# Four-layer board network: three masked attention layers and a gated graph layer

A Trainium2 kernel in raw Bass, and a series of changes to it. Each change is traced through the code, then its result is given.

The kernel carries groups of 256 tokens (four boards of 64) through three attention layers and one gated graph layer, with two slots in flight. A setup phase loads the raw matrices into `RAWM`, forms fused weights and bias rows on the tensor engine, and splits each weight into a high and a low float32r part. Its scratch views share memory with buffers of the main phase, such as `XN` and `HT`. PE, ACT, the vector engine and Pool then walk the same list `STEPS` through `passes`, which interleaves slot 1 behind slot 0 by a lag and a merge table from `ORDER`. Explicit semaphores, mainly one set per slot and a `setup` set, order all engines; the targets of the slot sets come from `Counts`.

## The inputs

The reference program's inputs, by name, type and shape:

~~~text
x: float32 [128, 64, 256]
adj: bool [128, 64, 64]
L0_gnn_Wq: float32 [256, 256]
L0_gnn_bq: float32 [256]
L0_gnn_Wk: float32 [256, 256]
L0_gnn_bk: float32 [256]
L0_gnn_Wv: float32 [256, 256]
L0_gnn_bv: float32 [256]
L0_gnn_Wo: float32 [256, 256]
L0_gnn_bo: float32 [256]
L1_gnn_Wq: float32 [256, 256]
L1_gnn_Wk: float32 [256, 256]
L1_gnn_Wv: float32 [256, 256]
L1_gnn_Wo: float32 [256, 256]
L1_gnn_bo: float32 [256]
L2_gnn_W: float32 [4, 256, 256]
L2_gnn_bW: float32 [4, 256]
L2_gnn_attn: float32 [4, 256, 256]
L2_gnn_A_w: float32 [256, 1024]
L2_gnn_fc_w: float32 [256, 256]
L2_gnn_g1_w: float32 [256, 256]
L2_gnn_g2_w: float32 [256, 256]
L2_gnn_gbias: float32 [256]
L3_gnn_Wq: float32 [256, 256]
L3_gnn_Wk: float32 [256, 256]
L3_gnn_Wv: float32 [256, 256]
L3_gnn_Wo: float32 [256, 256]
L3_gnn_bo: float32 [256]
~~~

## The kernel

This version passes the check below. Parts that the changes do not touch are left out, as marked.

~~~python
from contextlib import ExitStack
import concourse.bass as bass
import numpy as np
from concourse import mybir
F32 = mybir.dt.float32
F32R = mybir.dt.float32r
BF16 = mybir.dt.bfloat16
U8 = mybir.dt.uint8
ALU = mybir.AluOpType
ACT = mybir.ActivationFunctionType
AX_X = mybir.AxisListType.X
P = 128
SQ = 64
D = 256
DC = D // P
NB = 4
TOK = NB * SQ
TT = TOK // P
H2 = 4
L2 = 3
LO = 32
RW = P - LO + H2
SLOTS = 2
EPS = 1e-5
MASKED = -1e30
ATT = [dict(layer=0, heads=8, mats=0), dict(layer=1, heads=4, mats=4), dict(layer=3, heads=4, mats=8)]
HEADS_AT = [((0, 4), (1, 5), (3, 2), (6, 7)), ((0, 1), (3, 2)), ((0, 1), (3, 2))]
# ... lines 28 to 30 left out
SPLITS = [(M_W, R_WT, 4), (0, 0, 4), (4, 4, 4), (8, 8, 4), (M_A, R_AW, 4), (M_FG, R_FCT, 1), (M_G2, R_G2T, 1)]
# ... lines 32 to 51 left out
    c[[1, 3, 5], C_SELAB + 1] = 1
    for e in range(2):
        for part in (SQ * e, SQ * e + H2, SQ * e + LO):
            rows = np.arange(part, part + H2)
            c[rows, C_HEADS + rows - part] = 1
            c[rows, C_RT + SQ * e:C_RT + SQ * e + SQ] = 1
    c[:, C_HALF] = -0.5
    return c
H_BANKS, O_BANKS, Y_BANKS = (0, 3), (2, 0), (2, 3)
E_BANKS, WH_BANKS, S2_BANKS, AV_BANKS = (2, 3, 0, 1), (2, 3, 2, 3), (0, 1), ((0, 1), (2, 3))
HA_BANKS, G_BANKS, HAT_BANKS = (0, 1), (2, 3), (0, 1)
ORDER = {
    "pe": (40, (
        0, 0, 0, 0, 0, 0, 0, 0, 0, 1, 4, 0, 0, 0, 0, 0, 0, 0, 0, 0, 0, 0, 0, 1, 2, 1, 0, 0, 0, 2, 0, 0, 0,
        0, 2, 6, 0, 0, 0, 7, 0, 0, 0, 0, 0, 0, 0, 1, 5, 0, 0, 0, 4, 0, 0, 0, 2, 0, 2, 1, 0, 0, 0, 6, 3, 3,
        4, 0, 0, 6, 0, 2, 3, 2, 2, 1, 0, 3, 0, 4, 0, 0, 0, 5, 0, 0, 0, 0, 1, 2, 6, 1, 0, 0, 0, 0, 0, 1, 1,
        2, 0, 0, 0, 5)),
    "act": (43, (
        0, 0, 0, 0, 0, 0, 1, 1, 0, 3, 0, 0, 0, 0, 0, 0, 0, 0, 2, 0, 0, 0, 0, 0, 3, 0, 0, 4, 0, 0, 0, 0, 0,
        0, 0, 5, 5, 0, 2, 0, 0, 0, 0, 2, 0, 0, 0, 1, 0, 0, 12, 0, 0, 0, 0, 1, 6, 0, 0, 0, 5, 0, 4, 0, 0, 0,
        1, 8, 0, 0, 2, 3, 0, 0, 5, 0, 3, 0, 0, 2, 0, 0, 0, 0, 0, 0, 8, 2, 0, 3, 0, 0, 0, 0, 0, 1, 0, 0, 0,
        0, 1, 8, 0, 0)),
    "dve": (44, (
        0, 1, 0, 0, 0, 0, 1, 0, 2, 0, 0, 0, 0, 0, 0, 1, 1, 0, 0, 0, 0, 0, 6, 0, 0, 0, 0, 0, 0, 0, 0, 0, 0,
        5, 0, 7, 0, 1, 0, 0, 0, 2, 0, 1, 1, 5, 0, 0, 0, 0, 1, 1, 0, 0, 2, 0, 4, 0, 2, 4, 0, 4, 0, 1, 5, 4,
        1, 0, 2, 2, 2, 8, 0, 0, 0, 1, 2, 0, 0, 0, 1, 0, 0, 3, 2, 0, 3, 0, 1, 1, 0, 0, 2, 2, 1, 3, 2, 0, 0,
        0, 0, 2, 0, 1)),
    "pool": (45, (
        0, 0, 1, 0, 0, 0, 0, 0, 0, 0, 0, 0, 0, 0, 0, 0, 0, 0, 0, 0, 0, 0, 0, 0, 0, 0, 0, 0, 0, 0, 0, 0, 24,
        10, 0, 0, 0, 0, 0, 0, 0, 0, 0, 0, 0, 0, 0, 0, 0, 0, 0, 0, 0, 0, 0, 14, 0, 0, 0, 29, 0, 0, 0, 0, 0, 0,
        0, 0, 0, 0, 0, 0, 0, 0, 0, 0, 0, 0, 0, 0, 0, 0, 0, 0, 26, 0, 0, 0, 0, 0, 0, 0, 0, 0, 0, 0, 0, 0, 0,
        0, 0, 0, 0, 0)),
}
class Counts:
    def __init__(self, i, keep=lambda x: x):
        self.once = keep(i + 1)
        self.before = None if isinstance(i, int) and i == 0 else keep(i * 16)
        self.two = [keep(i * 2 + (n + 1)) for n in range(2)]
        self.four = [keep(i * 4 + (n + 1)) for n in range(4)]
        self.six = [keep(i * 6 + (n + 1)) for n in range(6)]
        self.eight = [keep(i * 8 + (n + 1)) for n in range(8)]
        self.att = [keep(i * 3 + (n + 1)) for n in range(3)]
        self.dma = keep(i * 16 + 16)
        self.dma2 = keep(i * 32 + 32)
def build(nc, x_in, adjq_in, adjt_in, mats_in, cols_in, rows_in, cst_in, out):
    GROUPS = x_in.shape[0] // TOK
    ITERS = GROUPS // SLOTS
# ... lines 99 to 103 left out
    with ctx:
        def sb(name, shape, dt, scope=ctx):
            return scope.enter_context(nc.sbuf_tensor(name, shape, dt))
        def sem(name):
            return ctx.enter_context(nc.semaphore(name))
        WHI = sb("w_hi", [P, MATS, DC, D], F32R)
        WLO = sb("w_lo", [P, MATS, DC, D], F32R)
        ROWS = sb("bias_rows", [P, D], F32R)
        SELR = sb("sel_rows", [P, 4, P], F32R)
        BOB = sb("out_bias", [P, 3, D], F32)
        BWB = sb("w_bias", [P, H2 * D], F32)
        CF = sb("consts", [P, P + SQ + 1 + H2], F32)
        STATIC = sb("static_masks", [P, 3, SQ], BF16)
        COLS = sb("bias_cols", [P, 12], F32)
        CVEC = sb("c_vec", [P, DC, H2], F32)
        UVEC = sb("u_vec", [P, DC, RW], F32R)
        S0 = sb("s0", [RW, 1], F32)
        IDENT = CF[:, 0:P]
        EYE = CF[:, P:P + SQ]
        HALF = CF[:, P + SQ:P + SQ + 1]
        HEADS = CF[:, P + SQ + 1:P + SQ + 1 + H2]
# ... lines 125 to 134 left out
        STATS = [m[:, 0:12].rearrange("p (t c) -> p t c", t=TT) for m in SMALL]
        MV = [m[:, 12:16].rearrange("p (t c) -> p t c", t=TT) for m in SMALL]
        VE = [m[:, 16:18] for m in SMALL]
        RSTD = [m[:, 18:20] for m in SMALL]
        ROWMAX = [m[:, 20:36] for m in SMALL]
        ROWSUM = [m[:, 36:52] for m in SMALL]
        RECIP = [m[:, 52:68] for m in SMALL]
        scope = ExitStack()
        RAWM = sb("raw_mats", [P, RAW, DC, D], F32, scope)
        T1 = RAWM[:, R_WT:R_WT + H2, :, :]
        RAWR = BWB
        RAWRH = HT[0][:, :, :, :].rearrange("p j c k -> p (j c k)")
        RAWC = sb("raw_consts", [P, CST], F32, scope)
        RAWROWS = HT[1][:, :, :, :].rearrange("p j c k -> p (j c k)")
        A1 = XN[0][:, 0:DC * H2].rearrange("p (c h) -> p c h", c=DC)
        S0M = XN[0][0:RW, 16:16 + H2]
        BVB = RAWM[:, R_ATT, :, 0:P]
        BPAD = XN[1][:, 0:DC * RW].rearrange("p (c r) -> p c r", c=DC)
        UPAD = XN[1][:, DC * RW:2 * DC * RW].rearrange("p (c r) -> p c r", c=DC)
        scope.close()
        scope = ExitStack()
        Q, K, V, PR, PTS, OT = ([] for _ in range(6))
        for s in range(SLOTS):
            Q.append(sb(f"qT{s}", [P, DC, TOK], F32, scope))
            K.append(sb(f"kT{s}", [P, DC, TOK], F32, scope))
            V.append(sb(f"v{s}", [P, TT, D], F32, scope))
            PR.append(sb(f"probs{s}", [P, 2, 512], F32, scope))
            PTS.append(sb(f"probsT{s}", [P, 2, 512], F32, scope))
            OT.append(sb(f"oT{s}", [P, 2, DC, TOK], F32R, scope))
            sb(f"pad_a{s}", [P, 3840], F32, scope)
        scope.close()
        scope = ExitStack()
        E, WH, R4, A, HTF, RS, F = ([] for _ in range(7))
        for s in range(SLOTS):
            E.append(sb(f"e{s}", [P, DC, TOK * H2], F32, scope))
            WH.append(sb(f"wh{s}", [P, TT, H2 * D], F32, scope))
            R4.append(sb(f"row_terms{s}", [P, TT, H2, SQ], F32R, scope))
            sb(f"pad_b{s}", [P, 1536], F32, scope)
            A.append(sb(f"aT{s}", [P, TT, H2 * SQ], F32, scope))
            HTF.append(sb(f"hTf{s}", [P, DC, TOK], F32, scope))
            RS.append(sb(f"rs{s}", [P, TT, SQ], F32R, scope))
            sb(f"pad_e{s}", [P, P], F32, scope)
            F.append(sb(f"f{s}", [P, 1024], F32, scope))
        scope.close()
        scope = ExitStack()
        CTH, CTL, HATT = ([] for _ in range(3))
        for s in range(SLOTS):
            CTH.append(sb(f"ct_hi{s}", [P, H2 * DC, TOK], F32R, scope))
            HATT.append(sb(f"hatT{s}", [P, 2, 512], F32R, scope))
            sb(f"pad_c{s}", [P, 1024], F32, scope)
            CTL.append(sb(f"ct_lo{s}", [P, H2 * DC, TOK], F32R, scope))
            sb(f"pad_d{s}", [P, 2304], F32, scope)
        scope.close()
        PS = ctx.enter_context(nc.psum_tensor("ps", [P, 8, 512], F32))
        def bank(s, n):
            return PS[:, 4 * s + n, :]
        def o_view(s, c):
            return PS[:, 4 * s + O_BANKS[c]:4 * s + O_BANKS[c] + 2, 0:P].rearrange("p e (t q) -> p t e q", q=SQ)
        def e_view(s, oc, h):
            return E[s][:, oc, :].rearrange("p (b h q) -> p b h q", h=H2, q=SQ)[:, :, h, :]
        def e_bank(s, b, oc):
            return bank(s, b)[:, oc * TOK:oc * TOK + TOK].rearrange("p (b q) -> p b q", q=SQ)
        def r_view(s, e):
            return bank(s, 1)[:, 0:TOK].rearrange("p (t e q) -> p t e q", t=TT, e=2)[:, :, e, :]
        def ct_view(x, t, e):
            return x[:, :, t * P + e * SQ:t * P + e * SQ + SQ]
        def av_bank(s, t, e):
            return bank(s, AV_BANKS[t][e]).rearrange("p (m q) -> p m q", q=SQ)
        ONCE = ["r_ps", "r_hi", "r_lo", "r4_ready", "x_ha", "res2"]
        TWICE = ["diff", "gated", "s2_ps", "tanh", "at_f", "av_ps", "ha_ps", "ha_sb", "hat_ps", "hat_hi", "hat_lo",
                 "g_ps", "gate_t", "masks", "hT_f", "e_act", "e_dve"]
        FOUR = ["e_ps", "wh_ps", "wh_sb", "ct_hi", "ct_lo"]
        NORM = ["bn", "var", "ve", "rstd", "xn_ready", "hT_ps", "hT_hi", "hT_lo"]
        ATTS = ["q_ps", "k_ps", "v_ps", "q_sb", "k_sb", "v_sb", "s_ps", "masked", "rowmax", "exp", "recip", "probs",
                 "pt_ps", "pt_sb", "o_ps", "oT_hi", "oT_lo", "y_ps", "res", "x_bias"]
        S = [{n: sem(f"{n}_{s}") for n in ONCE + TWICE + FOUR + NORM + ATTS + ["x_in", "adj_in", "adjT_in", "stored"]}
# ... lines 211 to 216 left out
        NORM_OF = (0, 1, 3, 2)
        def norm_count(a, v):
            return v.four[NORM_OF[a]]
        def units(a):
            first, blocks = ((0, 2), (4, 1), (6, 1))[a]
            return [(first + 2 * j + cj, 2 * j + cj, j, cj) for j in range(blocks) for cj in range(2)]
        def turned(a):
            us = units(a)
            return [us[0:2], us[2:4]] if len(us) == 4 else [us[0:1], us[1:2]]
        def norm_halves(a, v):
            return v.eight[2 * NORM_OF[a]:2 * NORM_OF[a] + 2]
        def att_steps(a):
            us = units(a)
            softmax = []
            for i in range(len(us) + 1):
                softmax += [("mask", a, u) for u in us[i:i + 1]] + [("max", a, u) for u in us[max(i - 1, 0):i]]
            return ([("bn", a, 0), ("bn", a, 1), ("stats", a, 0), ("norm", a, 0)] + [("masks", a, 0)] * (a == 0)
                    + [("turn", a, 0), ("turn", a, 1), ("q", a, 0), ("k", a, 0), ("v", a, 0)]
                    + [("scores", a, 0)] + softmax + [("soft", a, u) for u in us]
                    + [("pt", a, 0), ("pt", a, 1), ("heads", a, 0), ("pv", a, 0), ("pv", a, 1),
                       ("out", a, 0), ("out", a, 1)])
# ... lines 238 to 242 left out
        STEPS = att_steps(0) + att_steps(1) + L2_STEPS + att_steps(2)
        def passes(eng, step, order, unrolled=False):
            n = len(STEPS)
            lag, merge = order
            assert len(merge) == n and sum(merge) == n
            def turn(first, now, before):
                done = 0
                for k in range(n):
                    step(0, STEPS[k], now)
                    for done in range(done + 1, done + merge[k] + 1):
                        if done > lag:
                            step(1, STEPS[done - lag - 1], now)
                        elif not first:
                            step(1, STEPS[n - lag + done - 1], before)
            turn(True, Counts(0), None)
            if unrolled:
                for i in range(1, ITERS):
                    turn(False, Counts(i), Counts(i - 1))
            elif ITERS > 1:
                with eng.Fori(0, ITERS - 1) as i:
                    turn(False, Counts(i + 1, eng.snap), Counts(i, eng.snap))
            last = Counts(ITERS - 1)
            for k in range(n - lag, n):
                step(1, STEPS[k], last)
        def alone(eng):
            eng.sem_inc(setup["waited"], 1)
        @block.sync
        def _(sp):
# ... lines 271 to 273 left out
            for n in (4, 3, 5, 0, 1, 2, 6, 7):
                sp.dma_start(RAWM[:, 4 * n:4 * n + 4, :, :],
                             mats_in[4 * n:4 * n + 4, :, :].rearrange("m (c p) o -> p m c o", p=P)
                             ).then_inc(raw_sems[max(n - 2, 0)], 16)
            def load_x(s, g):
                sp.dma_start(X[s][:, :].rearrange("p (t d) -> p t d", t=TT), x_v[:, g, :, :]).then_inc(S[s]["x_in"], 16)
            def load_adj(s, g):
                for half in range(2):
                    sp.dma_start(ADJ8[s][SQ * half:SQ * half + SQ, :], adjq_v[:, g, :]).then_inc(S[s]["adj_in"], 16)
            def load_adjT(s, g):
                for e in range(2):
                    sp.dma_start(ADJT8[s][SQ * e:SQ * e + SQ, :, :], adjt_v[e, :, g, :, :]
                                 ).then_inc(S[s]["adjT_in"], 16)
# ... lines 287 to 313 left out
        def _(pool):
            nc.gpsimd.memset(RAWR[SQ:P, :], 0.0).then_inc(setup["padded"], 1)
            pool.wait_ge(setup["padded"], 1)
            nc.gpsimd.memset(UPAD[:, :, :], 0.0)
            nc.gpsimd.memset(BPAD[:, :, :], 0.0).then_inc(setup["zeroed"], 1)
            def step(s, what, v):
                k, a, i = what
                sm = S[s]
                if k == "stats":
                    n = norm_count(a, v)
                    pool.wait_ge(sm["ve"], n)
                    nc.gpsimd.tensor_tensor(RSTD[s], VE[s], HALF.broadcast_to([P, TT]), ALU.pow
                                            ).then_inc(sm["rstd"], 1)
                elif k == "norm" and a != L2:
                    pool.wait_ge(sm["xn_ready"], norm_halves(a, v)[1])
                    x = X[s][:, :].rearrange("p (t d) -> p t d", t=TT)
                    nc.gpsimd.tensor_tensor(x, x, BOB[:, a:a + 1, :].broadcast_to([P, TT, D]), ALU.add
                                            ).then_inc(sm["x_bias"], 1)
                elif k == "r":
                    pool.wait_ge(sm["r_lo"], v.once)
                    nc.gpsimd.tensor_tensor(
                        R4[s][:, :, :, :], RS[s][:, :, :].bitcast(F32).unsqueeze(2).broadcast_to([P, TT, H2, SQ]),
                        HEADS.unsqueeze(1).unsqueeze(3).broadcast_to([P, TT, H2, SQ]), ALU.mult
                        ).then_inc(sm["r4_ready"], 1)
            pool.wait_ge(setup["consts"], 1)
            pool.wait_ge(setup["vec_ps"], 2)
            for s in range(SLOTS):
                last = nc.gpsimd.memset(RS[s][:, :, :].bitcast(F32), 0.0)
            last.then_inc(setup["terms_zero"], 1)
            pool.wait_ge(setup["bo_sb"], 1)
            passes(pool, step, ORDER["pool"])
        @block.tensor
        def _(pe):
            def mm(o, lhsT, rhs, start, stop):
                return nc.tensor.matmul(o, lhsT, rhs, start=start, stop=stop, skip_group_check=True)
            def split3(o, terms, start=True, stop=True):
                n = 3 * len(terms)
                i = 0
                for lh, ll, rh, rl in terms:
                    for a, b in ((lh, rh), (lh, rl), (ll, rh)):
                        last = mm(o, a, b, start and i == 0, stop and i == n - 1)
                        i += 1
                return last
# ... lines 357 to 362 left out
            for c in range(DC):
                last = mm(PS[:, 5, c * P:c * P + P], RAWROWS[:, c * P:c * P + P], SELR[:, 1, :], True, True)
            last.then_inc(setup["bv_ps"], 1)
            pe.wait_ge(raw_sems[1], 16)
            pe.wait_ge(raw_sems[3], 16)
            for h in range(H2):
                for oc in range(DC):
# ... lines 370 to 379 left out
            for h in range(H2):
# ... lines 381 to 383 left out
                        last = mm(PS[:, h, ic * D:ic * D + D], RAWM[:, R_WNAT + h, c, ic * P:ic * P + P],
                                  T1[:, h, c, :], c == 0, c == DC - 1)
                last.then_inc(setup["g_ps"], 1)
            pe.wait_ge(raw_sems[5], 16)
            pe.wait_ge(setup["bv"], 1)
            for ic in range(DC):
                for c in range(DC):
                    last = mm(PS[:, 5, ic * D:ic * D + D], RAWM[:, R_FCNAT, c, ic * P:ic * P + P],
                              RAWM[:, R_G1T, c, :], c == 0, c == DC - 1)
            last.then_inc(setup["g_ps"], 1)
            pe.wait_ge(setup["vec_sb"], 1)
            pe.wait_ge(setup["bw_sb"], 1)
            for h in range(H2):
                for ic in range(DC):
                    for c in range(DC):
                        at = ic * H2 + h
                        mm(PS[:, 6, at:at + 1], T1[:, h, c, ic * P:ic * P + P], bcol[:, h, c:c + 1],
                           c == 0, c == DC - 1)
                        mm(PS[:, 7, at:at + 1], RAWM[:, R_WNAT + h, c, ic * P:ic * P + P], A1[:, c, h:h + 1],
                           c == 0, c == DC - 1)
            for c in range(DC):
                last = mm(PS[0:RW, 4, 0:H2], BPAD[:, c, :], A1[:, c, :], c == 0, c == DC - 1)
            last.then_inc(setup["vec_ps"], 1)
            pe.wait_ge(setup["consts"], 2)
            pe.wait_ge(setup["zeroed"], 1)
# ... lines 409 to 412 left out
            for n in range(3):
                o = PS[:, 5 + n // 2, n % 2 * D:n % 2 * D + D]
                last = mm(o, SELR[:, 1, :], RAWROWS[:, (n + 1) * D:(n + 1) * D + D], True, n > 0)
                if n == 0:
                    pe.wait_ge(raw_sems[0], 48)
                    for c in range(DC):
                        mm(o, BVB[:, c, :], RAWM[:, 3, c, :], False, c == DC - 1)
            last.then_inc(setup["bo_ps"], 1)
            def transposed_h(s, a, c, v):
                for t in range(TT):
                    if c == 0:
                        pe.wait_ge(S[s]["xn_ready"], norm_halves(a, v)[t])
                    last = nc.tensor.transpose(bank(s, H_BANKS[c])[:, t * P:t * P + P],
                                               XN[s][:, t * D + c * P:t * D + c * P + P], IDENT)
                last.then_inc(S[s]["hT_ps"], 1)
            def features_out(s, o, m, oc, halves=None):
                for c in range(DC):
                    if halves:
                        pe.wait_ge(S[s]["hT_hi"], halves[c])
                    mm(o, WHI[:, m, c, oc * P:oc * P + P], HT[s][:, 0, c, :], c == 0, False)
                    mm(o, WLO[:, m, c, oc * P:oc * P + P], HT[s][:, 0, c, :], False, False)
                for c in range(DC):
                    if halves:
                        pe.wait_ge(S[s]["hT_lo"], halves[c])
                    last = mm(o, WHI[:, m, c, oc * P:oc * P + P], HT[s][:, 1, c, :], False, c == DC - 1)
                return last
            def tokens_out(o, actT, t, m, start=True, ready=(), halves=()):
                at = slice(t * P, t * P + P)
                for c in range(DC):
                    if ready and t == 0:
                        pe.wait_ge(ready[0], halves[c])
                    mm(o, actT(0, c)[:, at], WHI[:, m, c, :], start and c == 0, False)
                    mm(o, actT(0, c)[:, at], WLO[:, m, c, :], False, False)
                for c in range(DC):
                    if ready and t == 0:
                        pe.wait_ge(ready[1], halves[c])
                    last = mm(o, actT(1, c)[:, at], WHI[:, m, c, :], False, c == DC - 1)
                return last
# ... lines 451 to 598 left out
            def step(s, what, v):
                k, a, i = what
                if a == L2:
                    l2(s, k, i, v)
                else:
                    att(s, k, a, i, v)
            passes(pe, step, ORDER["pe"], unrolled=True)
        @block.scalar
        def _(act):
            fn = nc.scalar.activation
            act.wait_ge(cst_ready, 48)
            fn(CF[:, 0:P + SQ], RAWC[:, C_ID:C_ID + P + SQ], ACT.Copy)
            fn(CF[:, P + SQ:P + SQ + 1 + H2], RAWC[:, C_HALF:C_HALF + 1 + H2], ACT.Copy).then_inc(setup["consts"], 1)
            fn(STATIC[:, :, :], RAWC[:, C_STATIC:C_STATIC + 3 * SQ], ACT.Copy)
            fn(SELR[:, :, :], RAWC[:, C_SELB:C_SELB + 4 * P], ACT.Copy).then_inc(setup["consts"], 1)
            act.wait_ge(setup["padded"], 1)
            fn(RAWRH[:, :], RAWR[:, :], ACT.Copy).then_inc(setup["rows"], 1)
            act.wait_ge(setup["bw_ps"], 1)
            for n in range(2):
                last = fn(BWB[:, n * 512:n * 512 + 512], PS[:, 6 + n, :], ACT.Copy)
            last.then_inc(setup["bw_sb"], 1)
            def split_hi(first, last):
                for m, r, k in SPLITS[first:last]:
                    act.wait_ge(raw_sems[max(r // 4 - 2, 0)], 48 if r < R_WNAT else 16)
                    fn(WHI[:, m:m + k, :, :], RAWM[:, r:r + k, :, :], ACT.Copy).then_inc(setup["w_hi"], 1)
            split_hi(0, 1)
            act.wait_ge(setup["w_lo"], 1)
            for h in range(H2):
                act.wait_ge(setup["t1_ps"], h + 1)
                fn(T1[:, h, :, :], PS[:, h, :], ACT.Copy).then_inc(setup["t1_sb"], 1)
            split_hi(1, 4)
            for n in range(H2 + 1):
                act.wait_ge(setup["g_ps"], n + 1)
                m, b = (M_G + n, n) if n < H2 else (M_FG + 1, 5)
                fn(WHI[:, m, :, :], PS[:, b, :], ACT.Copy).then_inc(setup["g_hi"], 1)
            split_hi(4, len(SPLITS))
            act.wait_ge(setup["bo_ps"], 1)
            fn(BOB[:, 0:2, :], PS[:, 5, :], ACT.Copy)
            last = fn(BOB[:, 2, :], PS[:, 6, 0:D], ACT.Copy)
            last.then_inc(setup["bo_sb"], 1)
            act.wait_ge(setup["terms_zero"], 1)
            def h_hi(s, c, halves):
                act.wait_ge(S[s]["hT_ps"], halves[c])
                fn(HT[s][:, 0, c, :], bank(s, H_BANKS[c])[:, 0:TOK], ACT.Relu).then_inc(S[s]["hT_hi"], 1)
            def att(s, k, a, i, v):
                sm, n = S[s], v.att[a]
                if k == "turn":
                    h_hi(s, i, norm_halves(a, v))
                elif k == "q":
                    act.wait_ge(sm["q_ps"], n)
                    if a == 0:
                        for oc in range(DC):
# ... lines 651 to 655 left out
                elif k == "v":
                    act.wait_ge(sm["v_ps"], n)
                    fn(V[s][:, :, :], bank(s, 3), ACT.Copy).then_inc(sm["v_sb"], 1)
                elif k == "max":
                    u, m, j, cj = i
                    act.wait_ge(sm["rowmax"], v.eight[u])
                    for b in range(NB):
                        at, row = (cj * NB + b) * SQ, m * NB + b
# ... lines 664 to 666 left out
                elif k == "pt":
                    act.wait_ge(sm["pt_ps"], v.six[2 * a + i])
                    us = turned(a)[i]
                    _, _, j, cj = us[0]
                    at = slice(cj * TOK, (cj + len(us)) * TOK)
                    fn(PTS[s][:, j, at], bank(s, 1 - i)[:, at], ACT.Copy).then_inc(sm["pt_sb"], 1)
                elif k == "pv":
                    act.wait_ge(sm["o_ps"], v.six[2 * a + i])
                    fn(OT[s][:, 0, i, :].rearrange("p (t e q) -> p t e q", t=TT, e=2), o_view(s, i), ACT.Copy
                       ).then_inc(sm["oT_hi"], 1)
            def l2(s, k, i, v):
                sm, n = S[s], v.once
                if k == "turn":
                    h_hi(s, i, norm_halves(L2, v))
                elif k == "r":
                    for c in range(DC):
                        act.wait_ge(sm["hT_lo"], norm_halves(L2, v)[c])
                        fn(HTF[s][:, c, :], bank(s, H_BANKS[c])[:, 0:TOK], ACT.Relu).then_inc(sm["hT_f"], 1)
                    act.wait_ge(sm["r_ps"], n)
                    for e in range(2):
                        own = slice(SQ * e, SQ * e + LO + H2)
                        last = fn(RS[s][own, :, :], r_view(s, e)[own, :, :], ACT.Identity, bias=S0[own, :])
                    last.then_inc(sm["r_hi"], 1)
                elif k == "e" and i % 2 == 0:
                    act.wait_ge(sm["e_ps"], v.four[i])
                    for oc in range(DC):
                        last = fn(e_view(s, oc, i), e_bank(s, E_BANKS[i], oc), ACT.Identity, bias=CVEC[:, oc, i:i + 1])
                    last.then_inc(sm["e_act"], 1)
                elif k == "s2":
                    act.wait_ge(sm["s2_ps"], v.two[i])
                    fn(A[s][:, i, :], bank(s, S2_BANKS[i])[:, 0:TOK], ACT.Tanh).then_inc(sm["tanh"], 1)
                elif k == "av":
                    act.wait_ge(sm["av_ps"], v.two[i])
                    for e in range(2):
                        fn(ct_view(CTH[s], i, e), av_bank(s, i, e), ACT.Relu).then_inc(sm["ct_hi"], 1)
                elif k == "ha":
                    act.wait_ge(sm["ha_ps"], v.two[i])
                    fn(F[s][:, i * D:i * D + D], bank(s, HA_BANKS[i])[:, 0:D], ACT.Copy).then_inc(sm["ha_sb"], 1)
                elif k == "hat":
                    act.wait_ge(sm["hat_ps"], v.two[i])
                    at = slice(i * TOK, i * TOK + TOK)
                    fn(HATT[s][:, 0, at], bank(s, HAT_BANKS[i])[:, 0:TOK], ACT.Copy).then_inc(sm["hat_hi"], 1)
                elif k == "g":
                    act.wait_ge(sm["g_ps"], v.two[i])
                    fn(XN[s][:, i * D:i * D + D], bank(s, G_BANKS[i])[:, D:2 * D], ACT.Tanh, scale=0.5
                       ).then_inc(sm["gate_t"], 1)
            def step(s, what, v):
                k, a, i = what
                if a == L2:
                    l2(s, k, i, v)
                else:
                    att(s, k, a, i, v)
            passes(act, step, ORDER["act"])
        @block.vector
        def _(dve):
            tt, ts, stt = nc.vector.tensor_tensor, nc.vector.tensor_scalar, nc.vector.scalar_tensor_tensor
            def lo_part(o, full, hi):
                return tt(o, full, hi.bitcast(F32), ALU.subtract)
            dve.wait_ge(setup["rows"], 1)
            tt(RAWR[:, :], RAWR[:, :], RAWRH[:, :].bitcast(F32), ALU.subtract).then_inc(setup["rows"], 1)
            dve.wait_ge(setup["rows"], 2)
            ts(RAWR[:, :], RAWR[:, :], RAWC[:, C_SELAB + 1:C_SELAB + 2], None, ALU.mult).then_inc(setup["rows"], 1)
            dve.wait_ge(setup["rows"], 3)
            stt(RAWROWS[:, :], RAWRH[:, :].bitcast(F32), RAWC[:, C_SELAB:C_SELAB + 1], RAWR[:, :], ALU.mult, ALU.add
                ).then_inc(setup["rows"], 1)
            dve.wait_ge(setup["rows"], 4)
            nc.vector.tensor_copy(ROWS[:, :], RAWROWS[:, 0:D].bitcast(F32)).then_inc(setup["rows"], 1)
            def split_lo(first, last):
                for n in range(first, last):
                    m, r, k = SPLITS[n]
                    dve.wait_ge(setup["w_hi"], n + 1)
                    lo_part(WLO[:, m:m + k, :, :], RAWM[:, r:r + k, :, :], WHI[:, m:m + k, :, :]
                            ).then_inc(setup["w_lo"], 1)
            split_lo(0, 1)
            dve.wait_ge(setup["zeroed"], 1)
            for part in range(0, P, LO):
                nc.vector.tensor_copy(BPAD[:, :, part:part + H2].rearrange("p c h -> p h c"),
                                      COLS[:, 4:12].rearrange("p (h c) -> p h c", h=H2))
            split_lo(1, 3)
            dve.wait_ge(setup["vec_ps"], 1)
            nc.vector.tensor_copy(A1[:, :, :], PS[:, 4, 0:DC * H2]).then_inc(setup["vec_sb"], 1)
            dve.wait_ge(setup["bv_ps"], 1)
            nc.vector.tensor_copy(BVB[:, :, :], PS[:, 5, 0:D]).then_inc(setup["bv"], 1)
            split_lo(3, 4)
            for n in range(H2 + 1):
# ... lines 752 to 762 left out
            dve.wait_ge(setup["u"], 1)
            nc.vector.tensor_copy(UVEC[:, :, :], UPAD[:, :, :]).then_inc(setup["u"], 1)
            dve.wait_ge(setup["u"], 2)
            for e in range(2):
                lo_part(UVEC[:, :, SQ * e + H2:SQ * e + 2 * H2], UPAD[:, :, SQ * e:SQ * e + H2],
                        UVEC[:, :, SQ * e:SQ * e + H2])
            tt(S0M[:, :], PS[0:RW, 4, 0:H2], HEADS[0:RW, :], ALU.mult).then_inc(setup["vec_sb"], 1)
            dve.wait_ge(setup["vec_sb"], 2)
            nc.vector.reduce_sum(S0[:, :], S0M[:, :], AX_X).then_inc(setup["vec_sb"], 1)
            dve.wait_ge(setup["vec_sb"], 3)
            def x_ready(s, a, t, v):
                sm = S[s]
                if a == L2:
                    dve.wait_ge(sm["res"], v.six[2 + t])
                elif a == 0:
                    dve.wait_ge(sm["x_in"], v.dma)
                elif a == 1:
                    dve.wait_ge(sm["res"], v.six[t])
                else:
                    dve.wait_ge(sm["res2"], v.once)
            def bn(s, a, t, v):
                x_ready(s, a, t, v)
                nc.vector.bn_stats(STATS[s][:, t, :], X[s][:, t * D:t * D + D]).then_inc(S[s]["bn"], 1)
            def stats(s, a, v):
                sm, n = S[s], norm_count(a, v)
                dve.wait_ge(sm["bn"], norm_halves(a, v)[1])
                alone(dve)
                for t in range(TT):
                    last = nc.vector.bn_aggr(MV[s][:, t, :], STATS[s][:, t, :])
                last.then_inc(sm["var"], 1)
                dve.wait_ge(sm["var"], n)
                ts(VE[s], MV[s][:, :, 1], EPS, None, ALU.add).then_inc(sm["ve"], 1)
            def norm(s, a, v, before):
                if a == 0 and before is not None:
                    dve.wait_ge(S[s]["stored"], before)
                dve.wait_ge(S[s]["rstd"], norm_count(a, v))
                for t in range(TT):
                    ts(XN[s][:, t * D:t * D + D], X[s][:, t * D:t * D + D], MV[s][:, t, 0:1],
                       RSTD[s][:, t:t + 1], ALU.subtract, ALU.mult).then_inc(S[s]["xn_ready"], 1)
            def masks(s, v):
                sm = S[s]
                dve.wait_ge(sm["adj_in"], v.dma2)
                ts(MASKA[s][:, :], ADJ8[s][:, :], -1.0, -MASKED, ALU.add, ALU.mult).then_inc(sm["masks"], 1)
                dve.wait_ge(sm["masks"], v.two[0])
                tt(MASKO[s][:, :].rearrange("p (b k) -> p b k", b=NB), MASKA[s][:, :].rearrange("p (b k) -> p b k", b=NB),
                   EYE.unsqueeze(1).broadcast_to([P, NB, SQ]), ALU.max).then_inc(sm["masks"], 1)
            def h_lo(s, c, halves):
                dve.wait_ge(S[s]["hT_hi"], halves[c])
                stt(HT[s][:, 1, c, :], bank(s, H_BANKS[c])[:, 0:TOK], 0.0,
                    HT[s][:, 0, c, :].bitcast(F32), ALU.max, ALU.subtract).then_inc(S[s]["hT_lo"], 1)
            def att(s, k, a, i, v):
# ... lines 814 to 850 left out
                elif k == "max":
                    u, m, j, cj = i
                    dve.wait_ge(sm["masked"], v.eight[u])
                    nc.vector.reduce_max(ROWMAX[s][:, m * NB:m * NB + NB], rows(PR[s][:, j, cj * TOK:cj * TOK + TOK]),
                                         AX_X, negate=True).then_inc(sm["rowmax"], 1)
                elif k == "soft":
                    u, m, j, cj = i
                    p = rows(PR[s][:, j, cj * TOK:cj * TOK + TOK])
                    recip = RECIP[s][:, m * NB:m * NB + NB]
                    dve.wait_ge(sm["exp"], v.eight[u])
                    nc.vector.reciprocal(recip, ROWSUM[s][:, m * NB:m * NB + NB]).then_inc(sm["recip"], 1)
                    dve.wait_ge(sm["recip"], v.eight[u])
                    tt(p, p, recip.unsqueeze(2).broadcast_to([P, NB, SQ]), ALU.mult).then_inc(sm["probs"], 1)
                elif k == "pv":
                    dve.wait_ge(sm["oT_hi"], v.six[2 * a + i])
# ... lines 866 to 873 left out
            def l2(s, k, i, v):
                sm, n = S[s], v.once
                if k == "bn":
                    bn(s, L2, i, v)
                elif k == "stats":
                    stats(s, L2, v)
                elif k == "norm":
                    norm(s, L2, v, None)
                elif k == "turn":
                    h_lo(s, i, norm_halves(L2, v))
                elif k == "r":
                    dve.wait_ge(sm["r_hi"], n)
                    for e in range(2):
                        low = slice(SQ * e + LO, SQ * e + LO + H2)
                        last = stt(RS[s][low, :, :], r_view(s, e)[low, :, :], S0[low, :],
                                   RS[s][low, :, :].bitcast(F32), ALU.add, ALU.subtract)
                    last.then_inc(sm["r_lo"], 1)
                elif k == "e" and i % 2 == 1:
                    dve.wait_ge(sm["e_ps"], v.four[i])
                    for oc in range(DC):
                        last = ts(e_view(s, oc, i), e_bank(s, E_BANKS[i], oc), CVEC[:, oc, i:i + 1], None, ALU.add)
                    last.then_inc(sm["e_dve"], 1)
                elif k == "wh":
                    t, pair = divmod(i, 2)
                    at = slice(pair * 512, pair * 512 + 512)
                    dve.wait_ge(sm["wh_ps"], v.four[i])
                    tt(WH[s][:, t, at], bank(s, WH_BANKS[i]), BWB[:, at], ALU.add).then_inc(sm["wh_sb"], 1)
                elif k == "s2":
                    if i == 0:
# ... lines 903 to 905 left out
                    view = A[s][:, i, :].rearrange("p (h q) -> p h q", h=H2)
                    tt(view, view, seen, ALU.mult).then_inc(sm["at_f"], 1)
                elif k == "av":
                    for e in range(2):
                        dve.wait_ge(sm["ct_hi"], v.four[2 * i + e])
                        stt(ct_view(CTL[s], i, e), av_bank(s, i, e), 0.0, ct_view(CTH[s], i, e).bitcast(F32),
                            ALU.max, ALU.subtract).then_inc(sm["ct_lo"], 1)
                elif k == "hat":
                    if i == 0:
                        dve.wait_ge(sm["ha_sb"], v.two[1])
                        tt(X[s][:, :], X[s][:, :], F[s][:, 0:512], ALU.add).then_inc(sm["x_ha"], 1)
                    dve.wait_ge(sm["hat_hi"], v.two[i])
                    at = slice(i * TOK, i * TOK + TOK)
                    lo_part(HATT[s][:, 1, at], bank(s, HAT_BANKS[i])[:, 0:TOK], HATT[s][:, 0, at]).then_inc(sm["hat_lo"], 1)
                elif k == "g":
                    dve.wait_ge(sm["gate_t"], v.two[i])
                    diff = F[s][:, 512 + i * D:512 + i * D + D]
                    tt(diff, bank(s, G_BANKS[i])[:, 0:D], F[s][:, i * D:i * D + D], ALU.subtract).then_inc(sm["diff"], 1)
                    dve.wait_ge(sm["diff"], v.two[i])
                    stt(diff, XN[s][:, i * D:i * D + D], 1.0, diff, ALU.add, ALU.mult).then_inc(sm["gated"], 1)
                elif k == "sum":
                    dve.wait_ge(sm["x_ha"], n)
                    dve.wait_ge(sm["gated"], v.two[1])
                    stt(X[s][:, :], F[s][:, 512:1024], 0.5, X[s][:, :], ALU.mult, ALU.add).then_inc(sm["res2"], 1)
            def step(s, what, v):
                k, a, i = what
                if a == L2:
                    l2(s, k, i, v)
                else:
                    att(s, k, a, i, v)
            passes(dve, step, ORDER["dve"])
def kernel(**inputs):
# ... lines 938 to 942 left out
    W = a["L2_gnn_W"]
# ... lines 944 to 961 left out
    args = [nc.dram_tensor(k, v.shape, mybir.dt.from_np(v.dtype), kind="ExternalInput").ap() for k, v in arrays.items()]
    out = nc.dram_tensor("out", (boards * SQ, D), F32, kind="ExternalOutput").ap()
# ... lines 964 to 967 left out
~~~

## The check

Each version is built for the chip and then run in the instruction-level simulator with its race detector on. The run must end, and the outputs must be finite and agree with the reference within bounds. A version can fail by a data race (a PSUM bank conflict among them), a semaphore race, a deadlock, NaN or inf, wrong values, a read of memory that it has not written, or a refusal by the build. The simulator fills memory that was never written with NaN and refuses most reads of bytes that still belong to an earlier tile.

## Change 1, to the kernel above

~~~diff
--- before.py
+++ after.py
@@ -731,6 +731,8 @@
                 ).then_inc(setup["rows"], 1)
             dve.wait_ge(setup["rows"], 4)
             nc.vector.tensor_copy(ROWS[:, :], RAWROWS[:, 0:D].bitcast(F32)).then_inc(setup["rows"], 1)
+            dve.wait_ge(setup["bv_ps"], 1)
+            nc.vector.tensor_copy(BVB[:, :, :], PS[:, 5, 0:D]).then_inc(setup["bv"], 1)
             def split_lo(first, last):
                 for n in range(first, last):
                     m, r, k = SPLITS[n]
~~~

The vector engine gains an early copy of `PS[:, 5, 0:D]` into `BVB`, with its own increment of `setup["bv"]`, ahead of `split_lo`, while the later copy stays. Two things are to be checked: whether the `RAWM[:, R_ATT, :, 0:P]` bytes under `BVB` have no load or split outstanding at the early write, and whether bank 5 still holds the same values, unwritten by PE, at the later copy.

`BVB` is `RAWM[:, R_ATT, :, 0:P]`, and the sync queue fills rows 0 to 31 of `RAWM` with eight DMAs, `for n in (4, 3, 5, 0, 1, 2, 6, 7)`, so one of them writes these bytes. Ahead of the early copy the vector engine waits for `setup["rows"]` up to 4 and for `setup["bv_ps"]` at 1. Its waits on `setup["w_hi"]`, behind which stand waits on `raw_sems`, are inside `split_lo`, further down. `bv_ps` comes from matmuls of `RAWROWS` with `SELR`, and `pe.wait_ge(raw_sems[1], 16)` and `pe.wait_ge(raw_sems[3], 16)` follow that increment on PE. The copy can write `raw_mats` while the load of the same bytes is in flight: two writes with no order.

PE's next products in bank 5, from `R_FCNAT`, are held by `pe.wait_ge(setup["bv"], 1)`. The early copy already meets that wait, so it no longer speaks for the later read of `PS[:, 5, 0:D]`. That is a second fault; the unordered write to `BVB` is met first, being earlier in the vector engine's program.

Verdict: it fails with a data race.

Result: the version failed with a data race.

~~~text
RaceCondition: Single-core race (core 0)
WRITE(raw_mats) without proper synchronization with prior op WRITE(raw_mats) that updates raw_in5 to 16, but this WRITE only waited on raw_in5 >= 0. The prior op is SDMA packets on HWDGE queue of SP (qSPDynamicHW) engines 0,1,2,3,4,5,6,7,8,9,10,11,12,13,14,15 (#5 on engine 0).
Prior Instruction I-57 :  SP DMACopy out=[dt.float32@raw_mats_set+10240:[[16384, 128], [256, 8], [1, 256]]] in=[dt.float32@mats_set+1310720:[[256, 128], [32768, 8], [1, 256]]] queue=qSPDynamicHW mode=Copy oob_is_err=True cce_op=AluOpType.bypass single_packet=False ant_dge_precooked=True  update:S[raw_in5]+=16
Current Instruction I-21231 : DVE TensorCopy wait:S[bv_ps]>=1 out=[dt.float32@raw_mats_set+10240:[[16384, 128], [256, 2], [1, 128]]] in=[dt.float32@ps_set+2560:[[4096, 128], [1, 256]]]  update:S[bv]++1
~~~

## Change 2, to the kernel above

This one passes the check and is taken as given; a later change starts from it.

~~~diff
--- before.py
+++ after.py
@@ -338,7 +338,7 @@
             pool.wait_ge(setup["consts"], 1)
             pool.wait_ge(setup["vec_ps"], 2)
             for s in range(SLOTS):
-                last = nc.gpsimd.memset(RS[s][:, :, :].bitcast(F32), 0.0)
+                last = nc.gpsimd.memset(RS[s][:, :].bitcast(F32), 0.0)
             last.then_inc(setup["terms_zero"], 1)
             pool.wait_ge(setup["bo_sb"], 1)
             passes(pool, step, ORDER["pool"])
~~~

## Change 3, to the kernel above

~~~diff
--- before.py
+++ after.py
@@ -148,7 +148,7 @@
         RAWROWS = HT[1][:, :, :, :].rearrange("p j c k -> p (j c k)")
         A1 = XN[0][:, 0:DC * H2].rearrange("p (c h) -> p c h", c=DC)
         S0M = XN[0][0:RW, 16:16 + H2]
-        BVB = RAWM[:, R_ATT, :, 0:P]
+        BVB = XN[0][:, D:2 * D].rearrange("p (c m) -> p c m", c=DC)
         BPAD = XN[1][:, 0:DC * RW].rearrange("p (c r) -> p c r", c=DC)
         UPAD = XN[1][:, DC * RW:2 * DC * RW].rearrange("p (c r) -> p c r", c=DC)
         scope.close()
~~~

`BVB` moves from a slice of `RAWM` to the upper `D` columns of `XN[0]`, with the copy into it and its matmul reads unchanged. Two things are to be checked: whether `XN[0][:, D:2*D]` holds no other live setup data between the copy and the last `BVB` matmul, and whether the first `norm` write to `XN[0]` is ordered after that matmul.

The other setup views of `XN[0]` are `A1`, columns 0 to 7, and `S0M`, columns 16 to 19; `BPAD` and `UPAD` lie in `XN[1]`. `BVB` now takes columns 256 to 511, as two blocks of 128. The vector engine fills all 256 of them from `PS[:, 5, 0:D]` after `dve.wait_ge(setup["bv_ps"], 1)` and increments `bv`. PE passes `pe.wait_ge(setup["bv"], 1)` before the `R_FCNAT` products, well ahead of `mm(o, BVB[:, c, :], RAWM[:, 3, c, :], False, c == DC - 1)`. The reads find the copied values, and neither neighbour touches them.

The first `norm` of slot 0 waits for `rstd`, which Pool raises inside `passes`. Pool enters `passes` after `pool.wait_ge(setup["bo_sb"], 1)`, and ACT raises `bo_sb` after `act.wait_ge(setup["bo_ps"], 1)`. That increment sits on the matmul of `n = 2`, issued after both `BVB` matmuls of `n = 0`. The Trainium skill's TensorE page states that matmuls start and end in program order, so `bo_ps` at 1 means the `BVB` reads are over before `norm` overwrites `XN[0]`.

Verdict: it passes the check.

Result: the version passed the check.

## Change 4, on top of change 2

~~~diff
--- before.py
+++ after.py
@@ -393,6 +393,13 @@
             last.then_inc(setup["g_ps"], 1)
             pe.wait_ge(setup["vec_sb"], 1)
             pe.wait_ge(setup["bw_sb"], 1)
+            for n, b in enumerate((4, 6, 7)):
+                mm(PS[:, b, D:2 * D], SELR[:, 1, :], RAWROWS[:, (n + 1) * D:(n + 1) * D + D], True, n > 0)
+                if n == 0:
+                    pe.wait_ge(raw_sems[0], 48)
+                    for c in range(DC):
+                        last = mm(PS[:, b, D:2 * D], BVB[:, c, :], RAWM[:, 3, c, :], False, c == DC - 1)
+            last.then_inc(setup["bo_ps"], 1)
             for h in range(H2):
                 for ic in range(DC):
                     for c in range(DC):
~~~

PE gains an extra set of output-bias matmuls into columns `D:2*D` of banks 4, 6 and 7, with an increment of `setup["bo_ps"]`, while the later set stays. Two things are to be checked: whether the earlier contents of those banks have been read before the new writes, and whether `bo_ps` at 1 still means that `PS[:, 5, :]` and `PS[:, 6, 0:D]` are ready for `BOB`.

Bank 4 held the values that the vector engine copies to `A1`, and banks 6 and 7 those that ACT copies to `BWB`. PE has passed `pe.wait_ge(setup["vec_sb"], 1)` and `pe.wait_ge(setup["bw_sb"], 1)` before the new matmuls, so those contents have been read.

`bo_ps` now reaches 1 at the second `BVB` matmul into bank 4, before the later set has put any bias into bank 5. ACT's `act.wait_ge(setup["bo_ps"], 1)` is met, and `fn(BOB[:, 0:2, :], PS[:, 5, :], ACT.Copy)` reads bank 5 while it holds the `R_FCNAT` product. The vector engine's `for n in range(H2 + 1):`, whose body is left out, has the range of ACT's loop over the five products, so it is taken to form their low parts, the last from bank 5. Through PE's waits on `vec_sb` and `bv`, `bo_ps` at 1 covers that engine only up to the `BVB` copy, ahead of `split_lo(3, 4)` and this loop.

The Trainium skill's PSUM page says that two engines on one bank and quadrant collide, reads against reads included. Here nothing orders the two reads. `BOB` would also receive the wrong values, but the unordered read itself is met first.

Verdict: it fails with a data race.

Result: the version failed with a data race.

~~~text
PsumBankConflict: PSUM bank conflict (core 0): Activation READ(ps) and the earlier DVE READ(ps) both use PSUM bank 5, partitions 0-31, and nothing orders them: the earlier instruction is DVE instruction #19 and engine Activation is only synchronized with DVE instructions through #13. Two engines may not access one 2048-byte PSUM bank within the same 32-partition quadrant at the same time, reads included and whether or not their bytes overlap (here partitions 0-127 on DVE and 0-127 on Activation): the bank is one single-ported RAM per partition and the hardware does not arbitrate. On trn2 the NEFF runs to completion and NRT reports TRAINIUM_NC_ERROR_TYPE_PSUM_COLLISION (NRT_EXEC_COMPLETED_WITH_ERR, code 1004), a colliding read can return corrupted data and a colliding Activation or DVE write is mostly dropped; measured for every pairing of a PE write, an Activation read or write and a DVE read or write in one block, clean across quadrants and across banks. Order the two with a semaphore wait, or put them on different banks. (neuron-cc's scheduler fences such pairs, in a pass concourse does not run; Tile serializes the accesses to each PSUM bank.)
[cut]
~~~
